# A change to a kernel

A Trainium2 kernel in raw Bass. Each change is traced through the code before it is run; then its result is given, and at the end why.

## The inputs

From the reference program:

~~~python
kernel_name = 'mk_cond_resid_d2_seqx_r8_1a7272'
~~~

The reference program's inputs, by name, type and shape:

~~~text
x: float32 [32, 32, 256]
cond_2048: float32 [32, 256]
L1_cond_ada_w: float32 [256, 1536]
L1_cond_ada_b: float32 [1536]
L1_cond_qkv_w: float32 [256, 6144]
L1_cond_qkv_b: float32 [6144]
L1_cond_out_w: float32 [2048, 256]
L1_cond_out_b: float32 [256]
L1_cond_ffn_w1: float32 [256, 1024]
L1_cond_ffn_b1: float32 [1024]
L1_cond_ffn_w2: float32 [1024, 256]
L1_cond_ffn_b2: float32 [256]
~~~

## The kernel

This version passes the check below. Parts that the changes do not touch are left out, as marked.

~~~python
from contextlib import ExitStack
import concourse.bass as bass
from concourse import mybir
F32 = mybir.dt.float32
F32R = mybir.dt.float32r
ALU = mybir.AluOpType
ACT = mybir.ActivationFunctionType
AX_X = mybir.AxisListType.X
P = 128
HALVES = 2
EPS = 1e-6
def cond_resid_block_kernel(nc, x, cond, ada_w, ada_b, qkv_w, qkv_b, out_w, out_b,
                            ffn_w1, ffn_b1, ffn_w2, ffn_b2, out):
    B, T, C = x.shape
    TOK = B * T
    CT = C // P
    INNER = out_w.shape[0]
    NH = INNER // P
    GH = 4
    NG = NH // GH
    HT = TOK // HALVES
    HB = B // HALVES
    TG = HT // P
    QB = P // T
    MLP = ffn_w1.shape[1]
    MT = MLP // P
    ADA = ada_w.shape[1] // P
    SCALE = float(P) ** -0.5
    PIECE = 512
    UNIT_BANKS = 2 * GH + TG
    assert T == 32 and HT == PIECE and GH * P == PIECE and CT == 2 and MT == 8
    B_QKV, B_ADA = 0, 3 * NH
    B_OUT = B_ADA + ADA
    B_F1 = B_OUT + CT
    B_F2 = B_F1 + MT
    NBIAS = B_F2 + CT
    SHIFT1, SCALE1, GATE1, SHIFT2, SCALE2, GATE2 = range(6)
    ADA1 = 2 * CT
    PE_LAGS = [[0] + list(range(6, 17)), [0] + list(range(6, 17)), [0] + list(range(6, 17))]
    DVE_LAGS = [[j for j in range(1, T) if j not in lags] for lags in PE_LAGS]
    ND = len(PE_LAGS[0]) * CT
    DVE_STEPS = [sum(CT * (len(d) + 1) for d in DVE_LAGS[:n]) for n in range(4)]
    CHUNKS = [(0, HT // 2), (HT // 2, HT // 2), (HT, HT)]
    NC = len(CHUNKS)
    NORMS = CHUNKS + [(0, HT), (HT, HT)]
    with ExitStack() as ctx:
        def sb(name, shape, dt=F32):
            return ctx.enter_context(nc.sbuf_tensor(name, shape, dt))
        def sem(name):
            return ctx.enter_context(nc.semaphore(name))
        x0 = sb("x0", [P, CT, TOK])
        xc = sb("xc", [P, CT, TOK])
        x1h = sb("x1h", [P, CT, TOK], F32R)
        x1l = sb("x1l", [P, CT, TOK], F32R)
        yacc = sb("yacc", [P, CT, TOK])
        raw = sb("raw", [P, 8 * PIECE])
        wh = sb("wh", [P, 8 * PIECE], F32R)
        wl = sb("wl", [P, 8 * PIECE], F32R)
        pool = sb("pool", [P, 16 * PIECE])
        pt = sb("pt", [P, HALVES, TG, GH, P])
        oh = sb("oh", [P, GH, HT], F32R)
        ol = sb("ol", [P, GH, HT], F32R)
        sd = sb("sd", [P, PIECE])
        pe_ = sb("pexp", [P, PIECE])
        pn = sb("pnorm", [P, PIECE])
# ... lines 66 to 69 left out
        bT = sb("bT", [P, NBIAS])
        condT = sb("condT", [P, CT, B])
        adaT = sb("adaT", [P, ADA, B])
        bg = sb("bg", [P, 3, GH])
# ... lines 74 to 79 left out
        with nc.sbuf_tensor("diag", [P, ND, P], F32) as diag, \
                nc.sbuf_tensor("adaw", [P, CT, ada_w.shape[1]], F32) as adaw:
# ... lines 82 to 86 left out
        v_sb = pool[:, 4096:8192].rearrange("p (s g n) -> p s g n", s=HALVES, g=TG)
        xtok = pool[:, 6144:8192].rearrange("p (n c) -> p n c", c=C)
        hf = q_sb
        sq2 = k_sb
        otok = v_sb
        banks = [ctx.enter_context(nc.psum_tensor(f"bank{i}", [P, 512], F32)) for i in range(8)]
        PB, S_BANK, OB, YB = banks[0:3], banks[3], banks[4:6], banks[6:8]
        s_x = [sem(f"x_chunk{n}_loaded") for n in range(NC)]
        s_row = [sem("cond_loaded"), sem("biases_loaded")]
        s_adaw = [sem("adaw_first_loaded"), sem("adaw_rest_loaded")]
        s_raw = [sem(f"raw_{n}_loaded") for n in ("q", "k", "v", "o")]
        s_const, s_id0, s_zero = sem("constants_set"), sem("ident_zeroed"), sem("pt_zeroed")
        s_condt, s_cond = sem("cond_transposed"), sem("cond_copied")
        s_bt, s_btc = sem("biases_transposed"), sem("biases_copied")
        s_bgfree, s_bg = sem("group_biases_free"), sem("group_biases_copied")
# ... lines 102 to 104 left out
        s_cpe, s_cdve = sem("conv_pe_done"), sem("conv_dve_steps")
# ... lines 106 to 111 left out
        s_proj, s_ev = sem("projections"), sem("projections_copied")
        s_s, s_mx, s_sd, s_e = sem("scores"), sem("score_max"), sem("scores_less_max"), sem("exps")
        s_sum, s_rc, s_pn, s_pt = sem("exp_sums"), sem("sum_recips"), sem("probs"), sem("probs_transposed")
        s_pv, s_ohi, s_olo = sem("attn_out"), sem("attn_out_high"), sem("attn_out_low")
        s_y, s_ya = sem("out_proj"), sem("out_proj_added")
        s_res, s_xs, s_gt = sem("residual_gated"), sem("residuals_summed"), sem("ffn_gated")
        s_f1, s_hf, s_hhi = sem("ffn_hidden"), sem("gelu_done"), sem("hidden_high")
# ... lines 119 to 122 left out
        def part(t, ct, span):
            return t[:, ct, span[0]:span[0] + span[1]]
        def half(t, ct, n):
            return part(t, ct, (n * HT, HT))
        def by_batch(ap):
            return ap.rearrange("p (b t) -> p b t", t=T)
        def ada(chunk, ct, span):
            b0, nb = span[0] // T, span[1] // T
            return adaT[:, CT * chunk + ct, b0:b0 + nb].unsqueeze(2).to_broadcast([P, nb, T])
        def ln_in(n, ct):
            return part(xc if n < NC else yacc, ct, NORMS[n])
        def ln_c(n, ct):
            return part(yacc if n < NC else x0, ct, NORMS[n])
        def ln_sq(n, ct):
            if n < NC:
                return part(x0, ct, NORMS[n])
            return half(x0, ct, 1) if n == NC else sq2[:, ct, :]
        CONV_BANKS = [PB[0:2], YB, OB]
        STAT_BANK = [S_BANK, S_BANK, PB[0], YB[0], OB[0]]
        RSTD_BANK = [S_BANK, S_BANK, PB[0], PB[0], OB[0]]
        x_v = x.rearrange("(n q) t c -> (q t) n c", q=QB)
        out_v = out.rearrange("(n q) t c -> (q t) n c", q=QB)
        qkv_v = qkv_w.rearrange("(k p) n -> p k n", p=P)
# ... lines 146 to 148 left out
            def load_x(n):
                t0, nt = CHUNKS[n][0] // P, CHUNKS[n][1] // P
                sp.dma_start(xtok[:, t0:t0 + nt, :], x_v[:, t0:t0 + nt, :]).then_inc(s_x[n], 16)
            def load_adaw(i, c0, c1):
                sp.dma_start(adaw[:, :, c0:c1], ada_w.rearrange("(k p) n -> p k n", p=P)[:, :, c0:c1])\
                    .then_inc(s_adaw[i], 16)
# ... lines 155 to 192 left out
        def _(g):
# ... lines 194 to 205 left out
            def low_parts(hg, pieces):
                for p in pieces:
                    cols = slice(PIECE * p, PIECE * (p + 1))
                    g.wait_ge(s_whi, hg * 8 + (p + 1))
                    g.tensor_tensor(wl[:, cols], raw[:, cols], wh[:, cols].bitcast(F32), ALU.subtract)\
                        .then_inc(s_wlo, 1)
            def rstd(n):
                nt = NORMS[n][1] // P
                g.wait_ge(s_ve, n + 1)
                g.tensor_tensor(rs[:, 0:nt], ve[:, 0:nt], mhalf[:, 0:nt], ALU.pow).then_inc(s_rs, 1)
            low_parts(0, range(0, 2))
            rstd(0)
            low_parts(0, range(2, 6))
            g.memset(pt[:, :, :, :, :], 0.0).then_inc(s_zero, 1)
            rstd(1)
            low_parts(0, range(6, 8))
            rstd(2)
# ... lines 223 to 230 left out
            def hidden_low(n, m):
                g.wait_ge(s_hhi, MT * n + m + 1)
                g.tensor_tensor(hl[:, m, :], hf[:, m % 4, :], hh[:, m, :].bitcast(F32), ALU.subtract)\
                    .then_inc(s_hlo[0], 1)
# ... lines 235 to 241 left out
        def _(a):
            a.dma_start(crow[:, :], cond).then_inc(s_row[0], 16)
            def high_parts(hg, pieces):
                first = isinstance(hg, int) and hg == 0
                for p in pieces:
                    cols = slice(PIECE * p, PIECE * (p + 1))
                    if p % 2 == 0:
                        a.wait_ge(s_raw[p // 2], hg * 16 + 16)
                        if not first:
                            if p < 6:
                                a.wait_ge(s_proj, hg * 24 - 8 + 4 * (p // 2))
                            else:
                                a.wait_ge(s_y, hg * 4)
                    a.activation(wh[:, cols], raw[:, cols], ACT.Copy).then_inc(s_whi, 1)
# ... lines 256 to 269 left out
            def group_biases(hg, first, count):
                if not (isinstance(hg, int) and hg == 0):
                    if first == 0:
                        a.wait_ge(s_ev, hg * 24)
                    else:
                        a.wait_ge(s_ohi, hg * 8)
                    a.sem_inc(s_bgfree, 1)
                if isinstance(hg, int) and hg == 0:
                    a.wait_ge(s_btc, 1)
                src = bT[:, B_QKV:B_QKV + 3 * NH].rearrange("p (w g h) -> p w g h", w=3, g=NG)
                a.activation(bg[:, first:first + count, :], src[:, first:first + count, bass.ds(hg, 1), :]
                             .rearrange("p w g h -> p w (g h)"), ACT.Copy).then_inc(s_bg, 1)
            def squares(n):
                for ct in range(CT):
                    a.wait_ge(s_xm, CT * n + ct + 1)
                    a.activation(ln_sq(n, ct), ln_c(n, ct), ACT.Square).then_inc(s_sq, 1)
            def x1_high(n):
                for ct in range(CT):
                    a.wait_ge(s_x1f, CT * n + ct + 1)
                    a.activation(part(x1h, ct, NORMS[n]), ln_c(n, ct), ACT.Copy).then_inc(s_hi, 1)
# ... lines 290 to 298 left out
            def evac(hg, u, j):
                a.wait_ge(s_proj, hg * 24 + (12 * u + j + 1))
                src = PB[j % 3][:, :]
                if j < 2 * GH:
                    dst = (q_sb if j < GH else k_sb)[:, j % GH, :]
                    a.activation(dst, src, ACT.Identity, bias=bg[:, j // GH, j % GH:j % GH + 1])\
                        .then_inc(s_ev, 1)
                else:
                    a.activation(v_sb[:, u, j - 2 * GH, :], src, ACT.Copy).then_inc(s_ev, 1)
            def evac_chunk(j):
# ... lines 309 to 318 left out
                else:
                    a.activation(v_sb[:, 0, t0 // P + i - 4, :], PB[j % 3][:, :], ACT.Copy).then_inc(s_ev, 1)
            def exps(hg, u):
                a.wait_ge(s_sd, hg * 2 + (u + 1))
                a.activation(pe_[:, :], sd[:, :], ACT.Exp, scale=SCALE).then_inc(s_e, 1)
            def o_high(hg, prev, heads):
                for h in heads:
                    a.wait_ge(s_pv, hg * 8 + (4 * prev + h + 1))
                    a.activation(oh[:, h, :], OB[h % 2][:, :], ACT.Identity,
                                 bias=bg[:, 2, h:h + 1]).then_inc(s_ohi, 1)
            def second_half(hg, last=False):
                for j in (5, 6, 7, 8):
                    evac(hg, 1, j)
                    if j == 5:
                        high_parts(hg + 1, range(0, 2))
                high_parts(hg + 1, range(2, 4))
                if last:
                    squares(3)
                evac(hg, 1, 9)
                exps(hg, 1)
                evac(hg, 1, 10)
                evac(hg, 1, 11)
                high_parts(hg + 1, range(4, 6))
            def group(hg, last=False):
                group_biases(hg, 0, 2)
                a.wait_ge(s_bg, hg * 2)
                for j in range(4):
                    evac(hg, 0, j)
                o_high(hg, -1, (0, 1))
                evac(hg, 0, 4)
                o_high(hg, -1, (2, 3))
                group_biases(hg, 2, 1)
                for j in (5, 6, 7, 8, 9):
                    evac(hg, 0, j)
                    if j == 7:
                        high_parts(hg, range(6, 8))
                exps(hg, 0)
                evac(hg, 0, 10)
                evac(hg, 0, 11)
                a.wait_ge(s_bg, hg * 2 + 1)
                for j in range(4):
                    evac(hg, 1, j)
                o_high(hg, 0, (0, 1))
                evac(hg, 1, 4)
                o_high(hg, 0, (2, 3))
                second_half(hg, last)
            a.wait_ge(s_bg, 1)
            for j in range(UNIT_BANKS):
# ... lines 367 to 370 left out
                    x1_high(1)
            high_parts(0, range(6, 8))
            exps(0, 0)
            squares(2)
            o_high(0, 0, range(0, 4))
            x1_high(2)
            for j in range(5):
                evac(0, 1, j)
            second_half(0)
            with a.Fori(1, NG - 1) as hg:
                group(hg)
            group(NG - 1, last=True)
            o_high(NG, -1, (0, 1, 2))
            x1_high(3)
            o_high(NG, -1, (3,))
            high_parts(NG, range(6, 8))
            def hidden(n, m):
                a.wait_ge(s_f1, MT * n + m + 1)
                if MT * n + m >= 4:
                    a.wait_ge(s_hlo[m % 2], (MT * n + m - 4) // 2 + 1)
                a.activation(hf[:, m % 4, :], PB[m % 3][:, :], ACT.Gelu,
                             bias=bT[:, B_F1 + m:B_F1 + m + 1]).then_inc(s_hf, 1)
                a.wait_ge(s_hf, MT * n + m + 1)
                a.activation(hh[:, m, :], hf[:, m % 4, :], ACT.Copy).then_inc(s_hhi, 1)
# ... lines 395 to 405 left out
        def _(v):
# ... lines 407 to 412 left out
            def conv(n, i0, i1):
                for i in range(i0, i1):
                    j = DVE_LAGS[n][i]
                    for ct in range(CT):
                        xs = by_batch(part(x0, ct, CHUNKS[n]))
                        acc = by_batch(part(xc, ct, CHUNKS[n]))
                        w = condT[:, ct, T - 1 - j:T - j]
                        if i == 0:
                            v.scalar_tensor_tensor(out=acc[:, :, j:], in0=xs[:, :, :T - j], scalar=w,
                                                   in1=xs[:, :, j:], op0=ALU.mult, op1=ALU.add).then_inc(s_cdve, 1)
                            v.tensor_copy(acc[:, :, 0:j], xs[:, :, 0:j]).then_inc(s_cdve, 1)
                        else:
                            v.wait_ge(s_cdve, DVE_STEPS[n] + (CT * (ct + 1) if i == 1 else CT * (i + 1) + ct - 1))
                            v.scalar_tensor_tensor(out=acc[:, :, j:], in0=xs[:, :, :T - j], scalar=w,
                                                   in1=acc[:, :, j:], op0=ALU.mult, op1=ALU.add).then_inc(s_cdve, 1)
            def conv_sum(n):
                nt = CHUNKS[n][1]
                v.wait_ge(s_cdve, DVE_STEPS[n + 1])
                for ct in range(CT):
                    v.wait_ge(s_cpe, CT * n + ct + 1)
                    acc = part(xc, ct, CHUNKS[n])
                    v.tensor_tensor(acc, acc, CONV_BANKS[n][ct][:, 0:nt], ALU.add).then_inc(s_in, 1)
            def centre(n):
                v.wait_ge(s_mean, n + 1)
                v.wait_ge(s_in, CT * (n + 1))
                for ct in range(CT):
                    v.tensor_tensor(ln_c(n, ct), ln_in(n, ct), STAT_BANK[n][:, 0:NORMS[n][1]], ALU.subtract)\
                        .then_inc(s_xm, 1)
            def scale_up(n):
                for ct in range(CT):
                    v.wait_ge(s_sq, CT * n + ct + 1)
                    c = by_batch(ln_c(n, ct))
                    v.tensor_tensor(c, c, ada(SCALE1 if n < NC else SCALE2, ct, NORMS[n]), ALU.mult)\
                        .then_inc(s_sc, 1)
            def var_eps(n):
                nt = NORMS[n][1] // P
                v.wait_ge(s_var, n + 1)
                v.tensor_scalar(ve[:, 0:nt], STAT_BANK[n][:, 0:nt], EPS, None, ALU.add).then_inc(s_ve, 1)
            def norm(n):
                v.wait_ge(s_rb, n + 1)
                v.wait_ge(s_sc, CT * (n + 1))
                for ct in range(CT):
                    v.tensor_tensor(ln_c(n, ct), ln_c(n, ct), RSTD_BANK[n][:, 0:NORMS[n][1]], ALU.mult)\
                        .then_inc(s_mod, 1)
            def shift(n):
                for ct in range(CT):
                    v.wait_ge(s_mod, CT * n + ct + 1)
                    c = by_batch(ln_c(n, ct))
                    v.tensor_tensor(c, c, ada(SHIFT1 if n < NC else SHIFT2, ct, NORMS[n]), ALU.add)\
                        .then_inc(s_x1f, 1)
            def x1_low(n):
                for ct in range(CT):
                    v.wait_ge(s_hi, CT * n + ct + 1)
                    v.tensor_tensor(part(x1l, ct, NORMS[n]), ln_c(n, ct),
                                    part(x1h, ct, NORMS[n]).bitcast(F32), ALU.subtract).then_inc(s_lo, 1)
            def modulation(m0, m1, bank_cols, scale, done):
                n = m1 - m0
                v.wait_ge(s_adap, 1 if m0 == 0 else 2)
                v.tensor_tensor(adaT[:, m0:m1, :], PB[2][:, 0:n * B].rearrange("p (m b) -> p m b", b=B),
                                bT[:, B_ADA + m0:B_ADA + m1].unsqueeze(2).to_broadcast([P, n, B]),
                                ALU.add).then_inc(s_adat, 1)
                v.wait_ge(s_adat, done + 1)
                sc = adaT[:, CT * scale:CT * (scale + 1), :]
                v.tensor_scalar(sc, sc, 1.0, None, ALU.add).then_inc(s_adat, 1)
                v.wait_ge(s_adat, done + 2)
            def softmax_front(hg, u):
                scores = S_BANK[:, :].rearrange("p (n k) -> p n k", k=T)
                v.wait_ge(s_s, hg * 2 + (u + 1))
                v.tensor_reduce(mx[:, :], scores, AX_X, ALU.max).then_inc(s_mx, 1)
                v.wait_ge(s_mx, hg * 2 + (u + 1))
                v.tensor_tensor(sd[:, :].rearrange("p (n k) -> p n k", k=T), scores,
                                mx[:, :].unsqueeze(2).to_broadcast([P, GH * TG, T]), ALU.subtract)\
                    .then_inc(s_sd, 1)
            def softmax_back(hg, u):
                e3 = pe_[:, :].rearrange("p (n k) -> p n k", k=T)
                v.wait_ge(s_e, hg * 2 + (u + 1))
                v.tensor_reduce(sm[:, :], e3, AX_X, ALU.add).then_inc(s_sum, 1)
                v.wait_ge(s_sum, hg * 2 + (u + 1))
                v.reciprocal(rc[:, :], sm[:, :]).then_inc(s_rc, 1)
                v.wait_ge(s_rc, hg * 2 + (u + 1))
                v.tensor_tensor(pn[:, :].rearrange("p (n k) -> p n k", k=T), e3,
                                rc[:, :].unsqueeze(2).to_broadcast([P, GH * TG, T]), ALU.mult)\
                    .then_inc(s_pn, 1)
                v.wait_ge(s_pn, hg * 2 + (u + 1))
                for b in range(QB):
                    rows_b = slice(T * b, T * (b + 1))
                    dst = pt[rows_b, u, :, :, T * b:T * (b + 1)].rearrange("p g h q -> p (g h) q")
                    v.transpose(dst, pn[rows_b, :].rearrange("p (n k) -> p n k", k=T)).then_inc(s_pt, 1)
            def o_low(hg, prev, heads):
                group = hg if prev >= 0 else hg - 1
                for h in heads:
                    v.wait_ge(s_ohi, hg * 8 + (4 * prev + h + 1))
                    v.scalar_tensor_tensor(out=ol[:, h, :], in0=OB[h % 2][:, :],
                                           scalar=bT[:, bass.ds(group * GH + (2 * NH + h), 1)],
                                           in1=oh[:, h, :].bitcast(F32), op0=ALU.add, op1=ALU.subtract)\
                        .then_inc(s_olo, 1)
            def add_y(hg, prev, first=False):
                hn = prev % 2
                for ct in range(CT):
                    v.wait_ge(s_y, hg * 4 + (2 * prev + ct + 1))
                    if first:
                        v.tensor_copy(half(yacc, ct, hn), YB[ct][:, :]).then_inc(s_ya, 1)
                    else:
                        v.wait_ge(s_ya, hg * 4 + (2 * prev + ct - 3))
                        v.tensor_tensor(half(yacc, ct, hn), half(yacc, ct, hn), YB[ct][:, :], ALU.add)\
                            .then_inc(s_ya, 1)
            def unit(hg, u, first_y=False):
                o_low(hg, u - 1, range(GH))
                add_y(hg, u - 1, first_y)
                softmax_front(hg, u)
                softmax_back(hg, u)
# ... lines 524 to 526 left out
            conv_sum(0)
            centre(0)
            v.wait_ge(s_btc, 1)
            modulation(0, ADA1, None, SCALE1, 0)
            v.wait_ge(s_xe[1], CT)
            conv(1, 0, 2)
            scale_up(0)
# ... lines 534 to 551 left out
            x1_low(1)
            conv(2, 5, len(DVE_LAGS[2]))
            softmax_front(0, 0)
            v.wait_ge(s_zero, 1)
            softmax_back(0, 0)
            conv_sum(2)
            centre(2)
            scale_up(2)
            o_low(0, 0, (0, 1))
            var_eps(2)
            o_low(0, 0, (2,))
            norm(2)
            shift(2)
            o_low(0, 0, (3,))
            x1_low(2)
            add_y(0, 0, first=True)
            modulation(ADA1, ADA, None, SCALE2, 2)
            softmax_front(0, 1)
            softmax_back(0, 1)
            unit(1, 0, first_y=True)
# ... lines 572 to 574 left out
                unit(hg, 1)
            unit(NG - 1, 0)
            def residual(n):
                span = NORMS[NC + n]
                for ct in range(CT):
                    v.wait_ge(s_ya, 2 * (2 * (NG - 1) + n) + ct + 1)
                    y = by_batch(half(yacc, ct, n))
                    v.scalar_tensor_tensor(out=y, in0=y, scalar=bT[:, B_OUT + ct:B_OUT + ct + 1],
                                           in1=ada(GATE1, ct, span), op0=ALU.add, op1=ALU.mult).then_inc(s_res, 1)
                for ct in range(CT):
                    v.wait_ge(s_res, CT * n + ct + 1)
                    v.tensor_tensor(half(yacc, ct, n), half(yacc, ct, n), half(xc, ct, n), ALU.add)\
                        .then_inc(s_in, 1)
            def residual_sum(n):
                for ct in range(CT):
                    v.wait_ge(s_in, CT * (NC + n) + ct + 1)
                    v.tensor_tensor(half(xc, ct, n), half(xc, ct, n), half(yacc, ct, n), ALU.add)\
                        .then_inc(s_xs, 1)
            o_low(NG - 1, 0, range(GH))
            add_y(NG - 1, 0)
            residual(0)
            centre(3)
            softmax_front(NG - 1, 1)
            scale_up(3)
            var_eps(3)
            softmax_back(NG - 1, 1)
            norm(3)
            o_low(NG, -1, (0, 1))
            shift(3)
            o_low(NG, -1, (2, 3))
            x1_low(3)
            add_y(NG, -1)
            residual(1)
            def hidden_low(n, m):
                v.wait_ge(s_hhi, MT * n + m + 1)
                v.tensor_tensor(hl[:, m, :], hf[:, m % 4, :], hh[:, m, :].bitcast(F32), ALU.subtract)\
                    .then_inc(s_hlo[1], 1)
# ... lines 612 to 633 left out
            def store_copy(n):
                v.wait_ge(s_ft, 2 * n + 1)
                v.tensor_copy(otok[:, 0, 2 * n, :], S_BANK[:, :]).then_inc(s_fe[0], 1)
# ... lines 637 to 645 left out
        def _(pe):
# ... lines 647 to 659 left out
            def conv(n, i0, i1):
                nt, last = CHUNKS[n][1], len(PE_LAGS[n]) - 1
                for i in range(i0, i1):
                    j = PE_LAGS[n][i]
                    for ct in range(CT):
                        if n == 0:
                            pe.wait_ge(s_diag[ct], i + 1)
                        xs = by_batch(part(x0, ct, CHUNKS[n]))
                        dst = by_batch(CONV_BANKS[n][ct][:, 0:nt])
                        m = pe.matmul(dst[:, :, j:], diag[:, CT * PE_LAGS[0].index(j) + ct, :], xs[:, :, :T - j],
                                      start=(i == 0), stop=(i == last))
                        if i == last:
                            m.then_inc(s_cpe, 1)
            def mean(n):
                pe.wait_ge(s_const, 2)
                pe.wait_ge(s_in, CT * (n + 1))
                for ct in range(CT):
                    m = pe.matmul(STAT_BANK[n][:, 0:NORMS[n][1]], ones[:, :], ln_in(n, ct),
                                  start=(ct == 0), stop=(ct == CT - 1))
                m.then_inc(s_mean, 1)
            def var(n):
                pe.wait_ge(s_sq, CT * (n + 1))
                for t in range(NORMS[n][1] // P):
                    for ct in range(CT):
                        m = pe.matmul(STAT_BANK[n][:, t:t + 1], ln_sq(n, ct)[:, t * P:(t + 1) * P], ones[:, 0:1],
                                      start=(ct == 0), stop=(ct == CT - 1))
                m.then_inc(s_var, 1)
            def spread(n):
                pe.wait_ge(s_rs, n + 1)
                for t in range(NORMS[n][1] // P):
                    m = pe.matmul(RSTD_BANK[n][:, t * P:(t + 1) * P], rs[:, t:t + 1].to_broadcast([P, P]),
                                  ident[:, :], start=True, stop=True)
                m.then_inc(s_rb, 1)
            def modulation(m0, m1):
                for i in range(m0, m1):
                    for kt in range(CT):
                        m = pe.matmul(PB[2][:, (i - m0) * B:(i - m0 + 1) * B], adaw[:, kt, i * P:(i + 1) * P],
                                      condT[:, kt, :], start=(kt == 0), stop=(kt == CT - 1))
                m.then_inc(s_adap, 1)
            pe.wait_ge(s_xe[0], CT)
# ... lines 700 to 709 left out
            mean(0)
            pe.wait_ge(s_adaw[0], 16)
            pe.wait_ge(s_btc, 1)
            modulation(0, ADA1)
            var(0)
            pe.wait_ge(s_xe[1], CT)
            pe.wait_ge(s_xe[2], CT)
# ... lines 717 to 732 left out
            def project(hg, u, js):
                toks = slice(u * HT, (u + 1) * HT)
                for j in js:
                    if j % GH == 0:
                        pe.wait_ge(s_wlo, hg * 8 + (2 * (j // GH) + 2))
                    pe.wait_ge(s_ev, hg * 24 + (12 * u + j - 2))
                    dst = PB[j % 3][:, :]
                    if j < 2 * GH:
                        for kt in range(CT):
                            c0 = 1024 * (j // GH) + PIECE * kt + P * (j % GH)
                            m = three(dst, slice(c0, c0 + P), (x1h[:, kt, toks], x1l[:, kt, toks]),
                                      kt == 0, kt == CT - 1)
                    else:
                        m = v_tile(dst, u * HT + P * (j - 2 * GH))
                    m.then_inc(s_proj, 1)
            def project_chunk(chunk, banks_of):
                t0, nt = CHUNKS[chunk]
                toks = slice(t0, t0 + nt)
                for i in banks_of:
                    j = 6 * chunk + i
                    if i % 2 == 0:
                        pe.wait_ge(s_wlo, i + 2)
                    if j >= 3:
                        pe.wait_ge(s_ev, j - 2)
                    if i < 4:
                        for h in range(2):
                            for kt in range(CT):
                                c0 = 1024 * (i // 2) + PIECE * kt + P * (2 * (i % 2) + h)
                                m = three(PB[j % 3][:, nt * h:nt * (h + 1)], slice(c0, c0 + P),
                                          (x1h[:, kt, toks], x1l[:, kt, toks]), kt == 0, kt == CT - 1)
                    else:
                        m = v_tile(PB[j % 3][:, :], t0 + P * (i - 4))
                    m.then_inc(s_proj, 1)
            def scores(hg, u):
                pe.wait_ge(s_ev, hg * 24 + (12 * u + (2 * GH if not (isinstance(hg, int) and hg + u == 0) else 10)))
                if not (isinstance(hg, int) and hg + u == 0):
                    pe.wait_ge(s_sd, hg * 2 + u)
                for h in range(GH):
                    for t in range(TG):
                        for b in range(QB):
                            c = t * P + b * T
                            m = pe.matmul(S_BANK[b * T:(b + 1) * T, (t * GH + h) * T:(t * GH + h + 1) * T],
                                          q_sb[:, h, c:c + T], k_sb[:, h, c:c + T], start=True, stop=True)
                m.then_inc(s_s, 1)
            def attend(hg, prev, h, first=False):
                hn = prev % 2
                if h == 0:
                    pe.wait_ge(s_pt, hg * 8 + (4 * prev + 4))
                    pe.wait_ge(s_ev, hg * 24 + (12 * prev + 12))
                if not (first and h < 2):
                    pe.wait_ge(s_olo, hg * 8 + (4 * prev + h - 1))
                for t in range(TG):
                    m = pe.matmul(OB[h % 2][:, t * P:(t + 1) * P], v_sb[:, hn, t, h * P:(h + 1) * P],
                                  pt[:, hn, t, h, :], start=True, stop=True)
                m.then_inc(s_pv, 1)
            def out_proj(hg, prev, h, first=False):
                pe.wait_ge(s_olo, hg * 8 + (4 * prev + h + 1))
                if h == 0:
                    pe.wait_ge(s_wlo, (hg if prev >= 0 else hg - 1) * 8 + 8)
                    if not first:
                        pe.wait_ge(s_ya, hg * 4 + 2 * prev)
                for ct in range(CT):
                    c0 = 3072 + C * h + P * ct
                    m = three(YB[ct][:, :], slice(c0, c0 + P), (oh[:, h, :], ol[:, h, :]), h == 0, h == GH - 1)
                    if h == GH - 1:
                        m.then_inc(s_y, 1)
            def unit(hg, u, last=False):
                project(hg, u, range(0, 4))
                attend(hg, u - 1, 0)
                attend(hg, u - 1, 1)
                project(hg, u, (4,))
                attend(hg, u - 1, 2)
                out_proj(hg, u - 1, 0)
                attend(hg, u - 1, 3)
                for h in (1, 2, 3):
                    out_proj(hg, u - 1, h)
                project(hg, u, (5, 6, 7, 8))
                if last:
                    mean(3)
                scores(hg, u)
                project(hg, u, (9, 10))
                if last:
                    var(3)
                project(hg, u, (11,))
# ... lines 817 to 827 left out
            project_chunk(1, range(0, 6))
            scores(0, 0)
            conv(2, 4, len(PE_LAGS[2]))
            mean(2)
            attend(0, 0, 0, True)
            attend(0, 0, 1, True)
            var(2)
            pe.wait_ge(s_adaw[1], 16)
            pe.wait_ge(s_ev, UNIT_BANKS)
            modulation(ADA1, ADA)
            attend(0, 0, 2, True)
            spread(2)
            out_proj(0, 0, 0, True)
            attend(0, 0, 3, True)
            for h in (1, 2, 3):
                out_proj(0, 0, h, True)
            pe.wait_ge(s_lo, CT * 3)
            project(0, 1, (0, 1))
            pe.wait_ge(s_adat, 4)
            project(0, 1, range(2, 9))
            scores(0, 1)
            project(0, 1, (9, 10, 11))
            with pe.Fori(1, NG - 1) as hg:
                unit(hg, 0)
                unit(hg, 1)
            unit(NG - 1, 0)
            unit(NG - 1, 1, last=True)
            pe.wait_ge(s_ev, 12 * 2 * NG)
            spread(3)
            for f, h in ((attend, 0), (attend, 1), (attend, 2), (out_proj, 0), (attend, 3),
                         (out_proj, 1), (out_proj, 2), (out_proj, 3)):
                f(NG, -1, h)
            def ffn1(n, tiles):
                if 0 in tiles:
                    pe.wait_ge(s_lo, CT * (NC + n + 1))
                    pe.wait_ge(s_wlo, 8 * NG + 4)
                toks = slice(n * HT, (n + 1) * HT)
                for i in tiles:
                    if i >= 3 or n:
                        pe.wait_ge(s_hf, MT * n + max(i - 2, 0))
                    for kt in range(CT):
                        c0 = MLP * kt + P * i
                        m = three(PB[i % 3][:, :], slice(c0, c0 + P), (x1h[:, kt, toks], x1l[:, kt, toks]),
                                  kt == 0, kt == CT - 1)
                    m.then_inc(s_f1, 1)
# ... lines 873 to 906 left out
_INS = ['x', 'cond_2048', 'L1_cond_ada_w', 'L1_cond_ada_b', 'L1_cond_qkv_w', 'L1_cond_qkv_b', 'L1_cond_out_w',
        'L1_cond_out_b', 'L1_cond_ffn_w1', 'L1_cond_ffn_b1', 'L1_cond_ffn_w2', 'L1_cond_ffn_b2']
_OUTS = [((32, 32, 256), 'float32')]
def kernel(**inputs):
# ... lines 911 to 916 left out
    for name in _INS:
        a = _np.ascontiguousarray(inputs[name])
        arrays[f"in_{name}_dram"] = a
        args.append(nc.dram_tensor(f"in_{name}_dram", a.shape, _mybir.dt.from_np(a.dtype), kind="ExternalInput").ap())
    for i, (shape, dtype) in enumerate(_OUTS):
        dt = _mybir.dt.from_np(_np.dtype(dtype))
        args.append(nc.dram_tensor(f"out_{i}_dram", shape, dt, kind="ExternalOutput").ap())
# ... lines 924 to 928 left out
~~~

## The check

Each version is built for the chip and then run in the instruction-level simulator with its race detector on. The run must end, and the outputs must be finite and agree with the reference within bounds. A version can fail by a data race, a semaphore race, a deadlock, NaN or inf, wrong values, a read of memory that it has not written, or a refusal by the build. The simulator fills memory that was never written with NaN and refuses most reads of bytes that still belong to an earlier tile.

## Change 1, to the kernel above

~~~diff
--- before.py
+++ after.py
@@ -57,7 +57,7 @@
         wh = sb("wh", [P, 8 * PIECE], F32R)
         wl = sb("wl", [P, 8 * PIECE], F32R)
         pool = sb("pool", [P, 16 * PIECE])
-        pt = sb("pt", [P, HALVES, TG, GH, P])
+        pt = sb("pt", [P, HALVES, TG, GH, T])
         oh = sb("oh", [P, GH, HT], F32R)
         ol = sb("ol", [P, GH, HT], F32R)
         sd = sb("sd", [P, PIECE])
@@ -89,13 +89,20 @@
         hf = q_sb
         sq2 = k_sb
         otok = v_sb
-        banks = [ctx.enter_context(nc.psum_tensor(f"bank{i}", [P, 512], F32)) for i in range(8)]
+        psum = ctx.enter_context(nc.psum_tensor("psum", [P, 8, 512], F32))
+        banks = [psum[:, i, :] for i in range(8)]
         PB, S_BANK, OB, YB = banks[0:3], banks[3], banks[4:6], banks[6:8]
+        def attn_banks(edge):
+            return psum[:, 0:4, :] if edge else psum[:, 4:8, :]
+        def attn_head(edge, h):
+            return attn_banks(edge)[:, :, P * h:P * (h + 1)]
+        def by_group(ap):
+            return ap.rearrange("p (b r) -> p b r", b=QB)
         s_x = [sem(f"x_chunk{n}_loaded") for n in range(NC)]
         s_row = [sem("cond_loaded"), sem("biases_loaded")]
         s_adaw = [sem("adaw_first_loaded"), sem("adaw_rest_loaded")]
         s_raw = [sem(f"raw_{n}_loaded") for n in ("q", "k", "v", "o")]
-        s_const, s_id0, s_zero = sem("constants_set"), sem("ident_zeroed"), sem("pt_zeroed")
+        s_const, s_id0 = sem("constants_set"), sem("ident_zeroed")
         s_condt, s_cond = sem("cond_transposed"), sem("cond_copied")
         s_bt, s_btc = sem("biases_transposed"), sem("biases_copied")
         s_bgfree, s_bg = sem("group_biases_free"), sem("group_biases_copied")
@@ -138,8 +145,8 @@
                 return part(x0, ct, NORMS[n])
             return half(x0, ct, 1) if n == NC else sq2[:, ct, :]
         CONV_BANKS = [PB[0:2], YB, OB]
-        STAT_BANK = [S_BANK, S_BANK, PB[0], YB[0], OB[0]]
-        RSTD_BANK = [S_BANK, S_BANK, PB[0], PB[0], OB[0]]
+        STAT_BANK = [S_BANK, S_BANK, OB[0], YB[0], OB[0]]
+        RSTD_BANK = [S_BANK, S_BANK, OB[0], OB[0], OB[0]]
         x_v = x.rearrange("(n q) t c -> (q t) n c", q=QB)
         out_v = out.rearrange("(n q) t c -> (q t) n c", q=QB)
         qkv_v = qkv_w.rearrange("(k p) n -> p k n", p=P)
@@ -216,7 +223,6 @@
             low_parts(0, range(0, 2))
             rstd(0)
             low_parts(0, range(2, 6))
-            g.memset(pt[:, :, :, :, :], 0.0).then_inc(s_zero, 1)
             rstd(1)
             low_parts(0, range(6, 8))
             rstd(2)
@@ -321,21 +327,22 @@
             def exps(hg, u):
                 a.wait_ge(s_sd, hg * 2 + (u + 1))
                 a.activation(pe_[:, :], sd[:, :], ACT.Exp, scale=SCALE).then_inc(s_e, 1)
-            def o_high(hg, prev, heads):
+            def o_high(hg, prev, heads, edge=False):
                 for h in heads:
-                    a.wait_ge(s_pv, hg * 8 + (4 * prev + h + 1))
-                    a.activation(oh[:, h, :], OB[h % 2][:, :], ACT.Identity,
+                    a.wait_ge(s_pv, hg * 2 + (prev + 1))
+                    a.activation(by_group(oh[:, h, :]), attn_head(edge, h), ACT.Identity,
                                  bias=bg[:, 2, h:h + 1]).then_inc(s_ohi, 1)
             def second_half(hg, last=False):
-                for j in (5, 6, 7, 8):
+                for j in (5, 6, 7):
                     evac(hg, 1, j)
                     if j == 5:
                         high_parts(hg + 1, range(0, 2))
                 high_parts(hg + 1, range(2, 4))
+                evac(hg, 1, 8)
+                exps(hg, 1)
+                evac(hg, 1, 9)
                 if last:
                     squares(3)
-                evac(hg, 1, 9)
-                exps(hg, 1)
                 evac(hg, 1, 10)
                 evac(hg, 1, 11)
                 high_parts(hg + 1, range(4, 6))
@@ -348,13 +355,13 @@
                 evac(hg, 0, 4)
                 o_high(hg, -1, (2, 3))
                 group_biases(hg, 2, 1)
-                for j in (5, 6, 7, 8, 9):
+                for j in (5, 6, 7):
                     evac(hg, 0, j)
-                    if j == 7:
-                        high_parts(hg, range(6, 8))
+                high_parts(hg, range(6, 8))
+                evac(hg, 0, 8)
                 exps(hg, 0)
-                evac(hg, 0, 10)
-                evac(hg, 0, 11)
+                for j in (9, 10, 11):
+                    evac(hg, 0, j)
                 a.wait_ge(s_bg, hg * 2 + 1)
                 for j in range(4):
                     evac(hg, 1, j)
@@ -371,8 +378,9 @@
                     x1_high(1)
             high_parts(0, range(6, 8))
             exps(0, 0)
+            o_high(0, 0, (0, 1), edge=True)
             squares(2)
-            o_high(0, 0, range(0, 4))
+            o_high(0, 0, (2, 3), edge=True)
             x1_high(2)
             for j in range(5):
                 evac(0, 1, j)
@@ -380,9 +388,8 @@
             with a.Fori(1, NG - 1) as hg:
                 group(hg)
             group(NG - 1, last=True)
-            o_high(NG, -1, (0, 1, 2))
+            o_high(NG, -1, range(GH), edge=True)
             x1_high(3)
-            o_high(NG, -1, (3,))
             high_parts(NG, range(6, 8))
             def hidden(n, m):
                 a.wait_ge(s_f1, MT * n + m + 1)
@@ -422,7 +429,7 @@
                                                    in1=xs[:, :, j:], op0=ALU.mult, op1=ALU.add).then_inc(s_cdve, 1)
                             v.tensor_copy(acc[:, :, 0:j], xs[:, :, 0:j]).then_inc(s_cdve, 1)
                         else:
-                            v.wait_ge(s_cdve, DVE_STEPS[n] + (CT * (ct + 1) if i == 1 else CT * (i + 1) + ct - 1))
+                            v.wait_ge(s_cdve, DVE_STEPS[n] + (2 * (ct + 1) if i == 1 else CT * i + ct + 1))
                             v.scalar_tensor_tensor(out=acc[:, :, j:], in0=xs[:, :, :T - j], scalar=w,
                                                    in1=acc[:, :, j:], op0=ALU.mult, op1=ALU.add).then_inc(s_cdve, 1)
             def conv_sum(n):
@@ -465,10 +472,10 @@
                     v.wait_ge(s_hi, CT * n + ct + 1)
                     v.tensor_tensor(part(x1l, ct, NORMS[n]), ln_c(n, ct),
                                     part(x1h, ct, NORMS[n]).bitcast(F32), ALU.subtract).then_inc(s_lo, 1)
-            def modulation(m0, m1, bank_cols, scale, done):
+            def modulation(m0, m1, bank, scale, done):
                 n = m1 - m0
                 v.wait_ge(s_adap, 1 if m0 == 0 else 2)
-                v.tensor_tensor(adaT[:, m0:m1, :], PB[2][:, 0:n * B].rearrange("p (m b) -> p m b", b=B),
+                v.tensor_tensor(adaT[:, m0:m1, :], bank[:, 0:n * B].rearrange("p (m b) -> p m b", b=B),
                                 bT[:, B_ADA + m0:B_ADA + m1].unsqueeze(2).to_broadcast([P, n, B]),
                                 ALU.add).then_inc(s_adat, 1)
                 v.wait_ge(s_adat, done + 1)
@@ -494,17 +501,16 @@
                                 rc[:, :].unsqueeze(2).to_broadcast([P, GH * TG, T]), ALU.mult)\
                     .then_inc(s_pn, 1)
                 v.wait_ge(s_pn, hg * 2 + (u + 1))
-                for b in range(QB):
-                    rows_b = slice(T * b, T * (b + 1))
-                    dst = pt[rows_b, u, :, :, T * b:T * (b + 1)].rearrange("p g h q -> p (g h) q")
-                    v.transpose(dst, pn[rows_b, :].rearrange("p (n k) -> p n k", k=T)).then_inc(s_pt, 1)
-            def o_low(hg, prev, heads):
+                v.transpose(pt[:, u, :, :, :].rearrange("p g h q -> p (g h) q"),
+                            pn[:, :].rearrange("p (n k) -> p n k", k=T)).then_inc(s_pt, 1)
+            def o_low(hg, prev, heads, edge=False):
                 group = hg if prev >= 0 else hg - 1
                 for h in heads:
                     v.wait_ge(s_ohi, hg * 8 + (4 * prev + h + 1))
-                    v.scalar_tensor_tensor(out=ol[:, h, :], in0=OB[h % 2][:, :],
+                    v.scalar_tensor_tensor(out=by_group(ol[:, h, :]), in0=attn_head(edge, h),
                                            scalar=bT[:, bass.ds(group * GH + (2 * NH + h), 1)],
-                                           in1=oh[:, h, :].bitcast(F32), op0=ALU.add, op1=ALU.subtract)\
+                                           in1=by_group(oh[:, h, :].bitcast(F32)), op0=ALU.add,
+                                           op1=ALU.subtract)\
                         .then_inc(s_olo, 1)
             def add_y(hg, prev, first=False):
                 hn = prev % 2
@@ -527,7 +533,7 @@
             conv_sum(0)
             centre(0)
             v.wait_ge(s_btc, 1)
-            modulation(0, ADA1, None, SCALE1, 0)
+            modulation(0, ADA1, PB[2], SCALE1, 0)
             v.wait_ge(s_xe[1], CT)
             conv(1, 0, 2)
             scale_up(0)
@@ -552,20 +558,18 @@
             x1_low(1)
             conv(2, 5, len(DVE_LAGS[2]))
             softmax_front(0, 0)
-            v.wait_ge(s_zero, 1)
             softmax_back(0, 0)
             conv_sum(2)
             centre(2)
+            o_low(0, 0, (0, 1), edge=True)
             scale_up(2)
-            o_low(0, 0, (0, 1))
+            o_low(0, 0, (2, 3), edge=True)
             var_eps(2)
-            o_low(0, 0, (2,))
             norm(2)
             shift(2)
-            o_low(0, 0, (3,))
             x1_low(2)
             add_y(0, 0, first=True)
-            modulation(ADA1, ADA, None, SCALE2, 2)
+            modulation(ADA1, ADA, OB[1], SCALE2, 2)
             softmax_front(0, 1)
             softmax_back(0, 1)
             unit(1, 0, first_y=True)
@@ -575,15 +579,20 @@
                 unit(hg, 1)
             unit(NG - 1, 0)
             def residual(n):
-                span = NORMS[NC + n]
                 for ct in range(CT):
                     v.wait_ge(s_ya, 2 * (2 * (NG - 1) + n) + ct + 1)
-                    y = by_batch(half(yacc, ct, n))
-                    v.scalar_tensor_tensor(out=y, in0=y, scalar=bT[:, B_OUT + ct:B_OUT + ct + 1],
-                                           in1=ada(GATE1, ct, span), op0=ALU.add, op1=ALU.mult).then_inc(s_res, 1)
+                    gate = adaT[:, CT * GATE1 + ct, n * HB:(n + 1) * HB].rearrange("p (t b) -> p b t", b=QB)
+                    dst = half(x0, ct, n).rearrange("p (t b q) -> p b t q", b=QB, q=T)
+                    y = half(yacc, ct, n).rearrange("p (b t q) -> p b t q", b=QB, q=T)
+                    for b in range(QB):
+                        m = v.scalar_tensor_tensor(out=dst[:, b], in0=y[:, b],
+                                                   scalar=bT[:, B_OUT + ct:B_OUT + ct + 1],
+                                                   in1=gate[:, b].unsqueeze(2).to_broadcast([P, TG, T]),
+                                                   op0=ALU.add, op1=ALU.mult)
+                    m.then_inc(s_res, 1)
                 for ct in range(CT):
                     v.wait_ge(s_res, CT * n + ct + 1)
-                    v.tensor_tensor(half(yacc, ct, n), half(yacc, ct, n), half(xc, ct, n), ALU.add)\
+                    v.tensor_tensor(half(yacc, ct, n), half(x0, ct, n), half(xc, ct, n), ALU.add)\
                         .then_inc(s_in, 1)
             def residual_sum(n):
                 for ct in range(CT):
@@ -593,15 +602,16 @@
             o_low(NG - 1, 0, range(GH))
             add_y(NG - 1, 0)
             residual(0)
+            softmax_front(NG - 1, 1)
             centre(3)
-            softmax_front(NG - 1, 1)
+            softmax_back(NG - 1, 1)
             scale_up(3)
             var_eps(3)
-            softmax_back(NG - 1, 1)
+            o_low(NG, -1, (0,), edge=True)
             norm(3)
-            o_low(NG, -1, (0, 1))
+            o_low(NG, -1, (1,), edge=True)
             shift(3)
-            o_low(NG, -1, (2, 3))
+            o_low(NG, -1, (2, 3), edge=True)
             x1_low(3)
             add_y(NG, -1)
             residual(1)
@@ -690,10 +700,10 @@
                     m = pe.matmul(RSTD_BANK[n][:, t * P:(t + 1) * P], rs[:, t:t + 1].to_broadcast([P, P]),
                                   ident[:, :], start=True, stop=True)
                 m.then_inc(s_rb, 1)
-            def modulation(m0, m1):
+            def modulation(m0, m1, bank):
                 for i in range(m0, m1):
                     for kt in range(CT):
-                        m = pe.matmul(PB[2][:, (i - m0) * B:(i - m0 + 1) * B], adaw[:, kt, i * P:(i + 1) * P],
+                        m = pe.matmul(bank[:, (i - m0) * B:(i - m0 + 1) * B], adaw[:, kt, i * P:(i + 1) * P],
                                       condT[:, kt, :], start=(kt == 0), stop=(kt == CT - 1))
                 m.then_inc(s_adap, 1)
             pe.wait_ge(s_xe[0], CT)
@@ -710,7 +720,7 @@
             mean(0)
             pe.wait_ge(s_adaw[0], 16)
             pe.wait_ge(s_btc, 1)
-            modulation(0, ADA1)
+            modulation(0, ADA1, PB[2])
             var(0)
             pe.wait_ge(s_xe[1], CT)
             pe.wait_ge(s_xe[2], CT)
@@ -774,19 +784,23 @@
                             m = pe.matmul(S_BANK[b * T:(b + 1) * T, (t * GH + h) * T:(t * GH + h + 1) * T],
                                           q_sb[:, h, c:c + T], k_sb[:, h, c:c + T], start=True, stop=True)
                 m.then_inc(s_s, 1)
-            def attend(hg, prev, h, first=False):
+            def attend(hg, prev, edge=False, first=False):
                 hn = prev % 2
-                if h == 0:
-                    pe.wait_ge(s_pt, hg * 8 + (4 * prev + 4))
-                    pe.wait_ge(s_ev, hg * 24 + (12 * prev + 12))
-                if not (first and h < 2):
-                    pe.wait_ge(s_olo, hg * 8 + (4 * prev + h - 1))
-                for t in range(TG):
-                    m = pe.matmul(OB[h % 2][:, t * P:(t + 1) * P], v_sb[:, hn, t, h * P:(h + 1) * P],
-                                  pt[:, hn, t, h, :], start=True, stop=True)
+                pe.wait_ge(s_pt, hg * 2 + (prev + 1))
+                pe.wait_ge(s_ev, hg * 24 + (12 * prev + 12))
+                if not first:
+                    pe.wait_ge(s_olo, hg * 8 + 4 * prev)
+                    pe.wait_ge(s_ya, hg * 4 + 2 * prev)
+                dst = attn_banks(edge)
+                for h in range(GH):
+                    for t in range(TG):
+                        for b in range(QB):
+                            keys, c0 = slice(b * T, (b + 1) * T), h * P + t * T
+                            m = pe.matmul(dst[:, b, c0:c0 + T], v_sb[keys, hn, t, h * P:(h + 1) * P],
+                                          pt[keys, hn, t, h, :], start=True, stop=True)
                 m.then_inc(s_pv, 1)
-            def out_proj(hg, prev, h, first=False):
-                pe.wait_ge(s_olo, hg * 8 + (4 * prev + h + 1))
+            def out_proj(hg, prev, h, edge=False, first=False):
+                pe.wait_ge(s_olo, hg * 8 + (4 * prev + (h + 1 if edge else GH)))
                 if h == 0:
                     pe.wait_ge(s_wlo, (hg if prev >= 0 else hg - 1) * 8 + 8)
                     if not first:
@@ -798,18 +812,14 @@
                         m.then_inc(s_y, 1)
             def unit(hg, u, last=False):
                 project(hg, u, range(0, 4))
-                attend(hg, u - 1, 0)
-                attend(hg, u - 1, 1)
-                project(hg, u, (4,))
-                attend(hg, u - 1, 2)
-                out_proj(hg, u - 1, 0)
-                attend(hg, u - 1, 3)
-                for h in (1, 2, 3):
+                attend(hg, u - 1)
+                project(hg, u, range(4, 8))
+                for h in range(GH):
                     out_proj(hg, u - 1, h)
-                project(hg, u, (5, 6, 7, 8))
+                scores(hg, u)
+                project(hg, u, (8,))
                 if last:
                     mean(3)
-                scores(hg, u)
                 project(hg, u, (9, 10))
                 if last:
                     var(3)
@@ -828,25 +838,22 @@
             project_chunk(1, range(0, 6))
             scores(0, 0)
             conv(2, 4, len(PE_LAGS[2]))
+            attend(0, 0, edge=True, first=True)
             mean(2)
-            attend(0, 0, 0, True)
-            attend(0, 0, 1, True)
+            pe.wait_ge(s_adaw[1], 16)
+            modulation(ADA1, ADA, OB[1])
             var(2)
-            pe.wait_ge(s_adaw[1], 16)
-            pe.wait_ge(s_ev, UNIT_BANKS)
-            modulation(ADA1, ADA)
-            attend(0, 0, 2, True)
+            out_proj(0, 0, 0, edge=True, first=True)
+            out_proj(0, 0, 1, edge=True, first=True)
             spread(2)
-            out_proj(0, 0, 0, True)
-            attend(0, 0, 3, True)
-            for h in (1, 2, 3):
-                out_proj(0, 0, h, True)
+            out_proj(0, 0, 2, edge=True, first=True)
+            out_proj(0, 0, 3, edge=True, first=True)
             pe.wait_ge(s_lo, CT * 3)
-            project(0, 1, (0, 1))
+            pe.wait_ge(s_olo, GH)
+            project(0, 1, range(0, 8))
+            scores(0, 1)
+            project(0, 1, range(8, 12))
             pe.wait_ge(s_adat, 4)
-            project(0, 1, range(2, 9))
-            scores(0, 1)
-            project(0, 1, (9, 10, 11))
             with pe.Fori(1, NG - 1) as hg:
                 unit(hg, 0)
                 unit(hg, 1)
@@ -854,9 +861,9 @@
             unit(NG - 1, 1, last=True)
             pe.wait_ge(s_ev, 12 * 2 * NG)
             spread(3)
-            for f, h in ((attend, 0), (attend, 1), (attend, 2), (out_proj, 0), (attend, 3),
-                         (out_proj, 1), (out_proj, 2), (out_proj, 3)):
-                f(NG, -1, h)
+            attend(NG, -1, edge=True)
+            for h in range(GH):
+                out_proj(NG, -1, h, edge=True)
             def ffn1(n, tiles):
                 if 0 in tiles:
                     pe.wait_ge(s_lo, CT * (NC + n + 1))
~~~

### Trace

1. The hunks, in diff order.
- `pt` shrinks to `[P, HALVES, TG, GH, T]`.
- One `psum` tensor replaces eight. `attn_banks(edge)` is banks 0-3 or 4-7. `s_zero` goes.
- `STAT_BANK[2]`, `RSTD_BANK[2]` and `RSTD_BANK[3]` become bank 4.
- The `pt` memset goes.
- `o_high` waits on one `s_pv` per unit and reads four banks. ACT evacuations, `exps` and `squares(3)` are reordered.
- The `conv` wait formula changes.
- DVE `modulation` takes a bank. One transpose replaces four. `o_low` reads four banks.
- The DVE start is reordered and the second modulation moves to bank 5.
- `residual` goes through `x0` with a permutation. The DVE tail is reordered.
- PE: `modulation`, `attend`, `out_proj`, `unit`, start and tail.

2. Conv wait. With CT = 2 the old form for i ≥ 2 is 2(i+1)+ct-1 = 2i+ct+1; the new form is 2i+ct+1. For i = 1 both give 2(ct+1). The formulas are identical.

3. Is `pt` fully written without the memset? `v.transpose(pt[:, u, :, :, :]...)` covers 128 partitions by 16 blocks of 32. The Trainium skill's VectorE page describes independently transposed 32×32 blocks, so partition quadrant b, block n = t·GH+h holds keys by queries. `scores` writes column `(t * GH + h) * T` in rows b·32, the same order. `attend` reads only `pt[keys, hn, t, h, :]`, K = 32 instead of a zero-padded 128, so no zeros are needed.

4. `attend` output. Bank b, column h·128+t·32+q. Row tile b always writes bank b, so different row tiles never share a bank. K starts at 0/32/64/96 and M = 128. Each matmul is its own start/stop group, so cleared bits damage no partial sum. `by_group(oh[:, h, :])` stores columns as (b t q).

5. Is that token permutation undone? `out_proj` keeps (b t q), and `yacc` accumulates it consistently. `residual` reads `"p (b t q) -> p b t q"` and writes `"p (t b q) -> p b t q"`. The gate is `"p (t b) -> p b t"` over 16 batches, so batch 4t+b meets token block t, b. The sum with `xc` is then in natural order, and values match.

6. Is `x0` free in `residual`? For n = 0, half 0 was conv input and square scratch, finished long before. `centre(3)` overwrites it after `s_in` 8, which follows the adds that read it. For n = 1, half 1 is `ln_sq(3)`, read by PE `var(3)`; `var_eps(3)` waited on `s_var` 4 earlier on DVE. The four STTs increment only on the last; the skill's PSUM page calls VectorE's queue strict FIFO, so the last completion covers the others.

7. Semaphore totals. `s_pt` now gives one per unit and is waited as `hg * 2 + (prev + 1)`: 1 for (0,0), 2 for (1,-1), 2·NG for the tail. `s_pv` likewise. `s_olo` and `s_ohi` stay at 8 per group: unit (1,-1) waits `s_olo` 4, unit (1,0) waits 8. `s_ya` at (1,-1) is 2, from `add_y(0, 0, first=True)`.

8. Bank reuse in the loop. `attend` writes banks 4-7 after `s_olo` (old attention read) and `s_ya` (old YB read). `out_proj` writes banks 6-7 only after `4 * prev + GH`, so all four `o_low` reads are done, and each `o_low` follows its `o_high` through `s_ohi`. `oh` and `ol` are rewritten after a new `s_pv`, which follows the former `out_proj` on PE.

9. First edge. `attend(0, 0, edge=True, first=True)` writes banks 0-3: `s_ev` 12 frees PB, `s_pt` 1 follows the S_BANK reads. `mean(2)` takes bank 4 after `s_in` 6, so `conv_sum(2)` has read banks 4 and 5; modulation then takes bank 5. `project(0, 1, ...)` is preceded by `pe.wait_ge(s_olo, GH)`, freeing banks 0-3. Before the loop reuses 4 and 5, `s_lo` 6 covers `norm(2)` and `s_adat` 4 covers the modulation read.

10. Deadlock at the first edge? PE: attend, mean, modulation, var, two out_proj, spread. DVE: `softmax_back`, `conv_sum(2)`, `centre(2)`, two `o_low`, `scale_up`, two more. ACT: two `o_high`, `squares(2)`, two `o_high`. `centre` needs mean, squares need centre, spread needs var; no cycle.

11. Middle trip, hg = 1, u = 0. PE project 0-3, attend, project 4-7. Project 7 waits for five evacuations of the unit; ACT does evac 4 after `o_high` (0,1), which needs only attend. ACT then does evac 5-7 and `high_parts(hg, 6..8)` waiting `s_y` 4, met by out_proj, which precedes scores. `scores` waits `s_ev` 24+8. `high_parts(hg + 1, range(2, 4))` needs `s_proj` 24hg+20, exactly unit 1's j = 7. No stall.

12. Last unit. `mean(3)` writes bank 6 after `s_in` 8, hence after both `add_y` reads. ACT: evac 8, exps, evac 9, `squares(3)`; PE has issued scores and project 8-10 by `var(3)`. DVE runs `softmax_front` before `centre(3)`, and both their inputs come earlier on PE. The chain completes.

13. Tail. `spread(3)` writes bank 4, whose attention reads ended before unit (NG-1,1)'s `out_proj`. The edge `attend` uses 0-3 after `s_ev` 24NG and `s_pt` 2NG. Edge `out_proj` writes 6-7 after `s_ya`, and bank 6's statistics were read before `s_rs` 4. `ffn1` writes PB after `s_lo` 8, and `x1_low(3)` follows every `o_low` on DVE. Closed.

14. Do ACT and DVE meet in a bank? After `o_high` of head 0, ACT reads columns 128-255 of all four banks for head 1 while DVE's `o_low` reads columns 0-127. Nothing orders these two. Before, `OB[h % 2]` kept them in different banks. The bytes are disjoint and both are reads, so this is no ordinary data race. The skill's PSUM page says that on silicon read against read in one bank and quadrant also raises `PSUM_COLLISION`. Whether the simulator's detector counts two reads is not settled by the printed lines; this remains open and is the real risk.

15. Operand legality. ACT and DVE may read PSUM; the four-bank pattern steps banks within a partition, which the skill's advanced page permits. Each STT has at most one PSUM input. The helper `three` and `load_group` are left out; no verdict rests on them.

16. Weighing: ordering, values and counts all close. The riskiest access is the paired four-bank read of `o_high` and `o_low`. Bytes written there are ordered by `s_pv` on one side and by `s_olo` on the other, leaving only read against read. The forecast is a pass, with a bank conflict as the main alternative.

Verdict before the run: it passes the check (chance of passing: 62 in 100).

### Result

The version failed with a data race.

~~~text
PsumBankConflict: PSUM bank conflict (core 0): DVE READ(psum) and the earlier Activation READ(psum) both use PSUM bank 0, partitions 0-31, and nothing orders them: the earlier instruction is Activation instruction #58 and engine DVE is only synchronized with Activation instructions through #57.
Prior Instruction I-358 : ACT Activation wait:S[attn_out]>=1 out=[dt.float32r@oh_set+512:[[2048, 128], [1, 512]]] in=[dt.float32@psum_set+128:[[4096, 128], [512, 4], [1, 128]], dt.float32@bg_set+9:[[12, 128], [1, 1]], 1, 0] func=ActivationFunctionType.Identity  update:S[attn_out_high]++1
Current Instruction I-1127 : DVE TensorScalarPtr wait:S[attn_out_high]>=1 out=[dt.float32r@ol_set:[[2048, 128], [1, 512]]] in=[dt.float32@psum_set:[[4096, 128], [512, 4], [1, 128]], dt.float32@bT_set+32:[[72, 128], [1, 1]], dt.float32@oh_set:[[2048, 128], [1, 512]]] op0=AluOpType.add reverse0=False op1=AluOpType.subtract reverse1=False apply_transpose=False is_tensor_scalar_addr=False is_scalar_tensor_tensor=True is_tensor_tensor_scan=False negate_second_output=False  update:S[attn_out_low]++1
~~~

## Trying a fix

Step 14 found this fault. ACT I-358 is `o_high` of head 1, reading `psum_set+128` in four banks. DVE I-1127 is `o_low` of head 0, whose `attn_out_high` >= 1 covers only head 0. A repair must complete all `GH` high reads before any low read; `o_low` serves every call.

~~~diff
--- before.py
+++ after.py
@@ -507,5 +507,5 @@
                 group = hg if prev >= 0 else hg - 1
                 for h in heads:
-                    v.wait_ge(s_ohi, hg * 8 + (4 * prev + h + 1))
+                    v.wait_ge(s_ohi, hg * 8 + (4 * prev + GH))
                     v.scalar_tensor_tensor(out=by_group(ol[:, h, :]), in0=attn_head(edge, h),
                                            scalar=bT[:, bass.ds(group * GH + (2 * NH + h), 1)],
~~~

Every `o_low` now follows all four `o_high` reads of its unit, and the next `o_high` already follows `s_olo` through `attend` and `s_pv`. The new risk is deadlock. At the first edge `squares(2)` stands between the high reads, but `centre(2)` precedes `o_low`; in the loop `evac` of piece 4 needs no low part; in the tail `var_eps(3)` comes first. Counts and space stay. A later hidden conflict remains possible, so a pass is likely rather than certain. Chance of passing: 82 in 100.

The patched version passed the check.

The run confirms that the single wait clears the conflict without a deadlock; the patched version was not run on a chip. It cures the fault and keeps the change, giving up the overlap of `o_low` with later heads' `o_high`. "A repair must complete all `GH` high reads" is too strong: it must only separate the two engines' reads, for example by any order, by different banks or by an SBUF copy. No other printed place needs mending.

## Why change 1 failed

The rule is that two engines may not use one PSUM bank and quadrant unordered, even as readers of disjoint columns. It comes from the message and the Trainium skill's PSUM page, which measured ScalarE-read against VectorE-read raising `PSUM_COLLISION`, colliding reads mostly returning wrong data. On a chip an overlap could therefore corrupt these reads (this kernel was not run there). Before the change neighbouring heads used different banks, and `attend` of head h waited for `s_olo` of head h-2.

The trace in hindsight. Step 14 found the very pair: "Nothing orders these two." It rightly called the pair "the real risk" and cited the page's read-against-read collision, but left the detector's treatment open, and the verdict still went to a pass. Yet the page includes reads against reads, and the bank conflict was reported as a data race, a class that the check lists. An unordered pair that the page calls a hardware error was the likeliest failure, so step 16's "ordering, values and counts all close" was false for this pair, and the forecast should have been a failure.

Step 8 stopped short as well. "each `o_low` follows its `o_high` through `s_ohi`" is true for one head, but says nothing of `o_high` of a later head against `o_low` of this one. The patched version closes that gap with one count. The recounted totals of steps 2, 7 and 11 hold.

To carry over. When a change makes accesses by different engines share a PSUM bank, check every unordered pair of accesses by two of TensorE, ScalarE and VectorE, by bank and quadrant, reads against reads included, and check whether one semaphore count now releases several heads at once.
